# A change to a kernel

A Trainium2 kernel in Tile for eight cores. Each change is traced through the code before it is run; then its result is given, and at the end why.

## The inputs

From the reference program:

~~~python
kernel_name = 'mk_seq_postln_d1_jaxref_r8_03d467'
~~~

The reference program's inputs, by name, type and shape, before any split over the cores:

~~~text
L0_attn_x: bfloat16 [1, 2048, 128]
L0_attn_W_in: bfloat16 [784, 128]
L0_attn_dt_W: bfloat16 [16, 16]
L0_attn_dt_b: bfloat16 [16]
L0_attn_A_log: bfloat16 [16]
L0_attn_D_param: bfloat16 [16]
L0_attn_W_out: bfloat16 [128, 128]
L0_attn_norm_w: bfloat16 [128]
L0_ffn_keys: bfloat16 [16, 128]
L0_ffn_w1: bfloat16 [16, 512, 128]
L0_ffn_b1: bfloat16 [16, 512]
L0_ffn_w2: bfloat16 [16, 128, 512]
L0_ffn_b2: bfloat16 [16, 128]
L0_ffn_rw: bfloat16 [16, 128]
L0_ffn_rb: bfloat16 [16]
~~~

## The kernel

This version passes the check below.

~~~python
import math
import numpy as np
import ml_dtypes
from concourse import mybir
import concourse.bass as bass
BF = mybir.dt.bfloat16
F32 = mybir.dt.float32
ACTF = mybir.ActivationFunctionType
ALU = mybir.AluOpType
AX = mybir.AxisListType
SH = ("core_a", "core_b", "hbm")
def input_shard_spec():
    return {
        "L0_attn_x": (None, SH, None),
        "L0_ffn_w1": (SH, None, None),
        "L0_ffn_w2": (SH, None, None),
        "L0_ffn_b1": (SH, None),
    }
def _consts():
    k = np.arange(128)[:, None]
    t = np.arange(128)[None, :]
    same = (k // 64) == (t // 64)
    i64 = np.arange(64)[None, :]
    ident = (k == t).astype(np.float32)
    tst = (same & (k > t)).astype(np.float32)
    tst128 = (k > t).astype(np.float32)
    ublk = (same & (k <= t)).astype(np.float32)
    cent = ident - 1.0 / 128
    mneg = np.where(i64 < (k % 64), -30000.0, 0.0).astype(np.float32)
    tri = ((k % 64) <= i64).astype(np.float32)
    bd = ((k // 16) == (i64 // 8)).astype(np.float32)
    lo = (k[:, 0] < 64).astype(np.float32)
    on, ze = np.ones(128, np.float32), np.zeros(128, np.float32)
    ind = np.stack([lo, on, on, on, ze, ze, ze, lo, on, lo], 1)
    cb = np.concatenate([tst, tst128, ublk, cent, mneg, tri, bd, ind], 1).astype(ml_dtypes.bfloat16)
    pres = ident.copy()
    pres[:, 127] = -1.0
    pres[127, :] = 0.0
    nh = np.full((128, 2), -0.5, np.float32)
    cf = np.concatenate([ident, pres, nh], 1).astype(np.float32)
    return cb, cf
def kernel(tc, ins, outs):
    nc = tc.nc
    V, S, P, T = nc.vector, nc.scalar, nc.gpsimd, nc.tensor
    x_d, win_d, dtw_d = ins["L0_attn_x"], ins["L0_attn_W_in"], ins["L0_attn_dt_W"]
    cb_np, cf_np = _consts()
    cb_d = nc.inline_tensor(cb_np, name="cbk")
    cf_d = nc.inline_tensor(cf_np, name="cfk")
    G = [list(range(8))]
    pid = V.partition_id()
    C128 = 1.0 / math.sqrt(128.0)
    with tc.sbuf_pool(name="sb", bufs=1) as sb, tc.psum_pool(name="ps", bufs=1) as ps, \
            tc.sbuf_pool(name="sh", bufs=12) as shp, tc.manual_schedule():
        def st(shape, dt, name):
            return sb.tile(shape, dt, name=name)
        def bk(k, dt=F32):
            return ps.tile([128, 512 if dt == F32 else 1024], dt, name="b%d" % k, tag="b%d" % k)
        xb = st([128, 2, 128], BF, "xb")
        wn = st([128, 6, 128], BF, "wn")
        wl = st([16, 128], BF, "wl")
        dtw = st([16, 16], BF, "dtw")
        cb = st([128, 714], BF, "cb")
        cf = st([128, 258], F32, "cf")
        wo = st([128, 128], BF, "wo")
        dtb = st([1, 16], BF, "dtb")
        ad = st([1, 32], BF, "ad")
        nw = st([128, 1], BF, "nw")
        keys = st([16, 128], BF, "keys")
        rw = st([16, 128], BF, "rw")
        rb = st([16, 1], BF, "rb")
        b2 = st([16, 128], BF, "b2")
        w1n = st([128, 2, 512], BF, "w1n")
        w2n = st([128, 2, 512], BF, "w2n")
        b1 = st([128, 2, 4], BF, "b1")
        ident = st([128, 128], BF, "ident")
        ones = st([128, 512], BF, "ones")
        wall = st([128, 2, 8, 1024], BF, "wall")
        wmine = st([128, 2, 1024], BF, "wmine")
        rx = st([128, 9, 18], F32, "rx")
        tx = st([128, 18], F32, "tx")
        gout = st([128, 2, 8, 128], BF, "gout")
        fin = st([128, 256], BF, "fin")
        u1 = st([128, 2, 132], F32, "u1")
        acc = st([128, 2, 132], F32, "acc")
        xpf = st([128, 2, 128], F32, "xpf")
        wTe = st([128, 256], BF, "wTe")
        wTo = st([128, 256], BF, "wTo")
        nc.sync.dma_start(out=xb[:], in_=x_d[0].rearrange("(t p) d -> p t d", p=128))
        nc.sync.dma_start(out=dtw[:], in_=dtw_d[:, :])
        nc.sync.dma_start(out=wl[:], in_=win_d[768:784])
        nc.sync.dma_start(out=wn[:, 0:4], in_=win_d[0:512].rearrange("(t p) d -> p t d", p=128))
        V.memset(ones[:], 1.0)
        P.dma_start(out=dtb[:], in_=ins["L0_attn_dt_b"][:].unsqueeze(0))
        P.dma_start(out=ad[:, 0:16], in_=ins["L0_attn_A_log"][:].unsqueeze(0))
        P.memset(ident[:], 0.0)
        P.affine_select(out=ident[:], in_=ident[:], compare_op=ALU.not_equal, fill=1.0, base=0, pattern=[[-1, 128]], channel_multiplier=1)
        P.dma_start(out=ad[:, 16:32], in_=ins["L0_attn_D_param"][:].unsqueeze(0))
        nc.sync.dma_start(out=keys[:], in_=ins["L0_ffn_keys"][:, :])
        nc.sync.dma_start(out=rw[:], in_=ins["L0_ffn_rw"][:, :])
        nc.sync.dma_start(out=wn[:, 4:6], in_=win_d[512:768].rearrange("(t p) d -> p t d", p=128))
        nc.sync.dma_start(out=cb[:], in_=cb_d[:, :])
        nc.sync.dma_start(out=w1n[:], in_=ins["L0_ffn_w1"].rearrange("e (p t) d -> p e (t d)", p=128))
        nc.sync.dma_start(out=b1[:], in_=ins["L0_ffn_b1"].rearrange("e (p t) -> p e t", p=128))
        nc.sync.dma_start(out=w2n[:], in_=ins["L0_ffn_w2"].rearrange("e d f -> d e f"))
        nc.sync.dma_start(out=nw[:], in_=ins["L0_attn_norm_w"][:].unsqueeze(1))
        nc.sync.dma_start(out=wo[:], in_=ins["L0_attn_W_out"][:, :])
        nc.sync.dma_start(out=rb[:], in_=ins["L0_ffn_rb"][:].unsqueeze(1))
        nc.sync.dma_start(out=cf[:], in_=cf_d[:, :])
        nc.sync.dma_start(out=b2[:], in_=ins["L0_ffn_b2"][:, :])
        S.preload_act_table_set("natural_log_exp_and_others")
        tst, tst128, ublk, cent = (cb[:, 128 * j:128 * (j + 1)] for j in range(4))
        mneg, tri, bdm = (cb[:, 512 + 64 * j:512 + 64 * (j + 1)] for j in range(3))
        ind = [cb[:, 704 + 5 * t:709 + 5 * t] for t in range(2)]
        identf, pres = cf[:, 0:128], cf[:, 128:256]
        nhalf = cf[:, 256:258]
        V.memset(wTe[:], 0.0)
        V.memset(wTo[:], 0.0)
        V.memset(rx[:, 0, :], 0.0)
        step = st([128, 17], F32, "step")
        V.memset(step[:, 0:9], 1.0)
        V.memset(step[:, 9:17], 0.0)
        before = st([128, 9], F32, "before")
        after = st([128, 9], F32, "after")
        V.tensor_copy(before[:], step[:, bass.ds(8 - pid, 9)])
        V.tensor_scalar(after[:], before[:], -1.0, 1.0, ALU.mult, ALU.add)
        V.memset(u1[:, :, 128:129], math.sqrt(128e-5))
        epsr = st([1, 2], BF, "epsr")
        e_hi = float(ml_dtypes.bfloat16(math.sqrt(128e-6) * (1 - 2.0 ** -8)))
        V.memset(epsr[:, 0:1], e_hi)
        V.memset(epsr[:, 1:2], math.sqrt(128e-6 - e_hi * e_hi))
        V.memset(xpf[:, :, 127:128], 1.0)
        def busy(t_, n, w=128):
            for _ in range(n):
                T.matmul(t_[:, 0:w], ones[:, 0:128], ones[:, 0:w], start=True, stop=True)
        scr = bk(6)
        busy(scr, 4, 512)
        xt2 = bk(2, BF)
        T.transpose(xt2[:16, 0:16], dtw[:], ident[:16, :16])
        dtwT = st([16, 16], BF, "dtwT")
        V.tensor_copy(dtwT[:], xt2[:16, 0:16])
        xt = bk(0, BF)
        for t in range(2):
            T.transpose(xt[:, 128 * t:128 * (t + 1)], xb[:, t, :], ident[:])
        xT = st([128, 256], BF, "xT")
        V.tensor_copy(xT[:], xt[:, 0:256])
        dp = bk(3)
        T.matmul(dp[:, 0:16], wl[:], dtwT[:], start=True, stop=True)
        wdt = st([128, 16], BF, "wdt")
        V.tensor_copy(wdt[:], dp[:, 0:16])
        cctx = tc.collective(replica_groups=G, shared_outs=[wall[:], rx[:], gout[:]], sems=8)
        cc = cctx.__enter__()
        dp = bk(7)
        dtp = dp[:, 0:32]
        bc = bk(4)
        sk = dict(skip_group_check=True)
        busy(scr, 1)
        T.matmul(dtp, ones[0:1, 0:128], dtb[:].unsqueeze(1).to_broadcast([1, 2, 16]), start=True, stop=False, **sk)
        busy(scr, 1)
        for t in range(2):
            T.matmul(dtp[:, 16 * t:16 * t + 16], xT[:, 128 * t:128 * t + 128], wdt[:], start=False, stop=(t == 1), **sk)
        na = st([128, 32], F32, "na")
        S.activation(na[:], dtp, ACTF.Abs)
        ee = st([128, 32], F32, "ee")
        S.activation(ee[:], na[:], ACTF.Exp, scale=-1.0)
        ll = st([128, 32], F32, "ll")
        S.activation(ll[:], ee[:], ACTF.Ln, bias=1.0)
        w0p = bk(5, BF)
        for j in range(4):
            T.transpose(w0p[:, 128 * j:128 * (j + 1)], wn[:, j, :], ident[:])
        busy(scr, 4)
        T.matmul(bc[:, 0:32], ones[0:1, 0:128], ad[:], start=True, stop=True)
        wT = st([128, 512], BF, "wT")
        posA = st([128, 16], F32, "posA")
        S.activation(posA[:], bc[:, 0:16], ACTF.Exp)
        dt = st([128, 32], F32, "dt")
        V.scalar_tensor_tensor(dt[:], dtp, 0.0, ll[:], ALU.max, ALU.add)
        V.tensor_copy(wT[:], w0p[:, 0:512])
        dA = st([128, 2, 16], BF, "dA")
        V.scalar_tensor_tensor(dA[:], dt[:].rearrange("p (t h) -> p t h", t=2), -1.0,
                               posA[:].unsqueeze(1).to_broadcast([128, 2, 16]), ALU.mult, ALU.mult)
        dAf = dA[:].rearrange("p t h -> p (t h)")
        Db = st([128, 16], F32, "Db")
        S.copy(Db[:], bc[:, 16:32])
        ksq = st([16, 128], F32, "ksq")
        nk = st([16, 1], F32, "nk")
        S.activation(ksq[:], keys[:], ACTF.Square, accum_out=nk[:])
        busy(scr, 3)
        nat = [bk(1), bk(2)]
        bnat = st([128, 2, 256], BF, "bnat")
        o1 = bk(4)
        T.matmul(nat[0][:], xT[:, 0:128], wT[:], start=True, stop=True)
        T.matmul(o1[:, 0:16], tst128, dA[:, 0], start=True, stop=False)
        T.matmul(o1[:, 0:16], ones[:, 0:128], dA[:, 1], start=False, stop=True)
        T.matmul(o1[:, 16:48], tst128, dAf, start=True, stop=True)
        T.matmul(o1[:, 48:80], tst, dAf, start=True, stop=True)
        T.matmul(nat[1][:], xT[:, 128:256], wT[:], start=True, stop=True)
        k2 = st([16, 128], F32, "k2")
        k3 = st([16, 128], F32, "k3")
        P.tensor_tensor(k2[:], keys[:], keys[:], ALU.add)
        P.tensor_tensor(k2[:], k2[:], rw[:], ALU.add)
        P.tensor_scalar(k3[:], k2[:], k2[:, 127:128], None, ALU.subtract)
        dAr = st([128, 2, 16, 16], BF, "dAr")
        for t in range(2):
            P.tensor_copy(dAr[:, t], dA[:, t, :].unsqueeze(2).to_broadcast([128, 16, 16]))
        def rep(t, g):
            return dAr[:, t, 8 * g:8 * g + 8, :].rearrange("p h n -> p (h n)")
        w1p = bk(6, BF)
        for j in range(2):
            T.transpose(w1p[:, 128 * j:128 * (j + 1)], wn[:, 4 + j, :], ident[:])
        cwv = w1p[:, 0:256].rearrange("p (h n) -> p h n", n=16)
        wev = wTe[:].rearrange("p (h n) -> p h n", n=16)
        wov = wTo[:].rearrange("p (h n) -> p h n", n=16)
        dp2 = bk(7)
        for g in range(2):
            for t in range(2):
                T.matmul(dp2[:, 5 * g:5 * g + 5], rep(t, g), ind[t], start=(t == 0), stop=(t == 1))
        clp = bk(3)
        for g in range(2):
            for t in range(2):
                T.matmul(clp[:, 256 * g + 128 * t:256 * g + 128 * t + 128], rep(t, g), ublk, start=True, stop=True)
        de = st([128, 5, 16], F32, "de")
        S.activation(de[:].rearrange("p v h -> p (v h)"), o1[:, 0:80], ACTF.Exp)
        S.copy(bnat[:, 1], nat[1][:, 256:512])
        dec = st([128, 2, 5], F32, "dec")
        dpv = dp2[:, 0:10].rearrange("p (g c) -> p g c", g=2)
        S.activation(tx[:, 0:2], dpv[:, :, 3], ACTF.Exp)
        S.activation(dec[:], dpv, ACTF.Exp)
        R = st([128, 2, 4, 4, 64], BF, "R")
        def mkR(eng, t, a):
            hd = dA[:, t, :].rearrange("p (g a r) -> p a g r", g=2, a=4)[:, a]
            eng.tensor_tensor(R[:, t, a].rearrange("p (g r) i -> p g r i", g=2), tri.unsqueeze(1).unsqueeze(1).to_broadcast([128, 2, 2, 64]),
                              hd.unsqueeze(3).to_broadcast([128, 2, 2, 64]), ALU.mult)
        mkR(V, 0, 0)
        V.tensor_copy(bnat[:, 0], nat[0][:, 256:512])
        for a in range(3):
            mkR(P, 1, a)
        w127 = [st([128, 4], BF, f"w127{e}") for e in range(2)]
        w1v = [w1n[:, e].rearrange("p (t d) -> p t d", t=4) for e in range(2)]
        for e in range(2):
            P.tensor_scalar(w127[e][:], w1v[e][:, :, 127], -1.0, None, ALU.mult)
            P.tensor_copy(w1v[e][:, :, 127], b1[:, e])
        sc = st([128, 5, 16], F32, "sc")
        dtv = dt[:].rearrange("p (t h) -> p t h", t=2)
        V.tensor_tensor(sc[:, 0:1], de[:, 0:1], dtv[:, 0:1], ALU.mult)
        V.tensor_tensor(sc[:, 1:5].rearrange("p (s t) h -> p s t h", s=2), de[:, 1:5].rearrange("p (s t) h -> p s t h", s=2),
                        dtv.unsqueeze(1).to_broadcast([128, 2, 2, 16]), ALU.mult)
        wx = [st([128, 128], BF, f"wx{j}") for j in range(5)]
        def mkwx(eng, out, src, scal):
            eng.tensor_tensor(out.rearrange("p (h q) -> p h q", h=16), src.rearrange("p (h q) -> p h q", h=16),
                              scal.unsqueeze(2).to_broadcast([128, 16, 8]), ALU.mult)
        mkwx(V, wx[0][:], nat[0][:, 0:128], sc[:, 0])
        mkwx(V, wx[2][:], nat[1][:, 0:128], sc[:, 2])
        el = st([128, 2, 256], BF, "el")
        S.activation(el[:].rearrange("p g t -> p (g t)"), clp[:], ACTF.Exp)
        scr = bk(5)
        busy(scr, 4)
        sp = bk(0)
        for g in range(2):
            for i, (t, v) in enumerate([(0, 0), (1, 2)]):
                T.matmul(sp[:, 64 * g:64 * g + 64], bnat[:, t, 128 * g:128 * g + 128], wx[v][:, 64 * g:64 * g + 64], start=(i == 0), stop=(i == 1))
        V.tensor_copy(wev[:, 0::2], cwv[:, 0::2])
        V.tensor_copy(wov[:, 1::2], cwv[:, 1::2])
        wTc = st([128, 256], BF, "wTc")
        tm = st([128, 2, 64], F32, "tm")
        V.tensor_tensor(tm[:], sp[:, 0:128].rearrange("p (g c) -> p g c", g=2), bdm.unsqueeze(1).to_broadcast([128, 2, 64]), ALU.mult)
        V.tensor_reduce(tx[:, 2:18].rearrange("p (g q) -> p g q", g=2), tm[:].rearrange("p g (h q) -> p g q h", h=8), axis=AX.X, op=ALU.add)
        n1 = cc.remote_dma_broadcast_einops(rx[:, 1:9, :], tx[:], remote_sem=cc.sems[1], repeat="R p f -> S p R f")
        cc.wait_inc(cc.sems[1], n1, acquire=[rx[:]])
        sk = dict(skip_group_check=True)
        bt = st([128, 2, 256], BF, "bt")
        cm = st([128, 2, 2, 256], BF, "cm")
        xz = st([128, 2, 256], BF, "xz")
        wx0 = st([128, 2, 128], BF, "wx0")
        wTD = st([128, 128], BF, "wTD")
        clo = st([128, 2, 256], BF, "clo")
        cco = st([128, 2, 256], BF, "cco")
        hb = st([128, 4, 2, 64], BF, "hb")
        Sx, Ls, cbs = [], [], {}
        def decay(a, k):
            d = bk(k)
            T.matmul(d[:], ident[:], mneg.unsqueeze(1).to_broadcast([128, 8, 64]), start=True, stop=False)
            for t in range(2):
                T.matmul(d[:, 256 * t:256 * t + 256], tst, R[:, t, a].rearrange("p h i -> p (h i)"), start=False, stop=(t == 1))
            return d
        def decay_exp(a, d):
            L = st([128, 512], BF, f"L{a}")
            S.activation(L[:], d[:], ACTF.Exp)
            Ls.append(L)
        def scores(a, k):
            d = bk(k)
            for t in range(2):
                for c in range(2):
                    for g in range(2):
                        tok = 128 * t + 64 * c
                        T.matmul(d[64 * c:64 * c + 64, 256 * t + 128 * g:256 * t + 128 * g + 128],
                                 bt[32 * a:32 * a + 32, g, tok:tok + 64], cm[32 * a:32 * a + 32, :, g, tok:tok + 64],
                                 start=True, stop=True)
            cbs[a] = d
        def smul(a):
            s_ = st([128, 512], BF, f"S{a}")
            V.tensor_tensor(s_[:], cbs[a][:], Ls[a][:], ALU.mult)
            Sx.append(s_)
        def prep_w1(e, k):
            hw = bk(k)
            for t in range(4):
                T.matmul(hw[:, 128 * t:128 * t + 128], w1v[e][:, t], ident[:], start=True, stop=False, **sk)
                T.matmul(hw[0:127, 128 * t:128 * t + 128], w127[e][:, t:t + 1].to_broadcast([128, 127]), ident[:], start=False, stop=True, **sk)
            return hw
        def prep_w2(e, k):
            hw = bk(k)
            for t in range(4):
                T.matmul(hw[:, 128 * t:128 * t + 128], w2n[:, e, t:512:4], cent, start=True, stop=True)
            return hw
        def prep_out(e, u, hw):
            S.copy(wmine[:, e, 512 * u:512 * u + 512], hw[:])
        def send(e, u):
            f = slice(512 * u, 512 * u + 512)
            sem = cc.sems[2 + 2 * e + u]
            n = cc.remote_dma_broadcast_einops(wall[:, e, :, f], wmine[:, e, f], remote_sem=sem, repeat="R p f -> S p R f")
            cc.wait_inc(sem, n, acquire=[wall[:, e, :, f]])
        bp = bk(4)
        for g in range(2):
            T.matmul(bp[:, 256 * g:256 * g + 256], wT[:, 256 + 128 * g:256 + 128 * g + 128], xT[:], start=True, stop=True)
        S.copy(bt[:].rearrange("p g t -> p (g t)"), bp[:])
        d0 = decay(0, 3)
        cq = [bk(6), bk(7)]
        for q, w_ in enumerate([wTe, wTo]):
            for g in range(2):
                T.matmul(cq[q][:, 256 * g:256 * g + 256], w_[:, 128 * g:128 * g + 128], xT[:], start=True, stop=True)
            S.copy(cm[:, q].rearrange("p g t -> p (g t)"), cq[q][:])
        V.tensor_copy(wTc[:], w1p[:, 0:256])
        mkR(V, 0, 1)
        mkwx(V, wx[1][:], nat[0][:, 0:128], sc[:, 1])
        mkwx(V, wx[3][:], nat[0][:, 0:128], sc[:, 3])
        mkwx(V, wx[4][:], nat[1][:, 0:128], sc[:, 4])
        for t in range(2):
            S.copy(xz[:, t], nat[t][:, 0:256])
        mkR(V, 0, 2)
        mkR(P, 1, 3)
        mkR(P, 0, 3)
        sa = st([128, 2, 8, 9], F32, "sa")
        sT = st([128, 16, 9], F32, "sT")
        sH = st([128, 16, 9], F32, "sH")
        am = st([128, 2, 9], F32, "am")
        P.tensor_tensor(am[:], rx[:, :, 0:2].rearrange("p r g -> p g r"), before[:].unsqueeze(1).to_broadcast([128, 2, 9]), ALU.mult)
        P.tensor_tensor(am[:], am[:], after[:].unsqueeze(1).to_broadcast([128, 2, 9]), ALU.add)
        P.tensor_copy(sa[:], am[:].unsqueeze(2).to_broadcast([128, 2, 8, 9]))
        P.tensor_tensor(sT[:], rx[:, :, 2:18].rearrange("p q c -> p c q"), before[:].unsqueeze(1).to_broadcast([128, 16, 9]), ALU.mult)
        zc = st([128, 2, 128], BF, "zc")
        wp = prep_w1(0, 4)
        lp = bk(5)
        for g in range(2):
            gs = slice(64 * g, 64 * g + 64)
            T.matmul(lp[:, 128 + 64 * g:192 + 64 * g], bnat[:, 0, 128 * g:128 * g + 128], wx[1][:, gs], start=True, stop=True)
        for g in range(2):
            gs = slice(64 * g, 64 * g + 64)
            T.matmul(lp[:, 64 * g:64 + 64 * g], bnat[0:64, 0, 128 * g:128 * g + 128], wx[3][0:64, gs], start=True, stop=True)
            T.matmul(lp[:, 256 + 64 * g:320 + 64 * g], bnat[0:64, 1, 128 * g:128 * g + 128], wx[4][0:64, gs], start=True, stop=True)
        cfull = bk(0)
        for g in range(2):
            T.matmul(cfull[:, 256 * g:256 * g + 256], wTc[:, 128 * g:128 * g + 128], xT[:], start=True, stop=True)
        V.tensor_tensor(hb[:, 0:3].rearrange("p c g q -> p (c g) q"), lp[:, 0:384].rearrange("p (k q) -> p k q", q=64),
                        bdm.unsqueeze(1).to_broadcast([128, 6, 64]), ALU.mult)
        prep_out(0, 0, wp)
        send(0, 0)
        mkwx(P, wTD[:], wT[:, 0:128], Db[:])
        for t in range(2):
            mkwx(P, wx0[:, t], xz[:, t, 0:128], dtv[:, t])
        decay_exp(0, d0)
        d1 = decay(1, 6)
        decay_exp(1, d1)
        scores(1, 7)
        scores(0, 4)
        V.tensor_tensor(clo[:].rearrange("p g t -> p (g t)"), cfull[:], el[:].rearrange("p g t -> p (g t)"), ALU.mult)
        V.tensor_scalar(zc[:], xz[:, :, 128:256], -80.0, None, ALU.max)
        d2 = decay(2, 1)
        decay_exp(2, d2)
        scores(2, 2)
        d3 = decay(3, 3)
        V.tensor_tensor_scan(sH[:].rearrange("p c q -> p (c q)"), sa[:].rearrange("p g c q -> p (g c q)"), sT[:].rearrange("p c q -> p (c q)"), 0.0, ALU.mult, ALU.add)
        smul(0)
        scores(3, 4)
        th = st([128, 2, 128], F32, "th")
        S.activation(th[:], zc[:], ACTF.Exp, scale=-1.0)
        decay_exp(3, d3)
        S.activation(th[:], th[:], ACTF.Ln, bias=1.0)
        S.activation(th[:], th[:], ACTF.Exp, scale=-1.0)
        P.tensor_copy(cco[:, :, 0:64], clo[:, :, 0:64])
        for g in range(2):
            P.tensor_tensor(cco[:, g, 64:256].rearrange("p (c i) -> p c i", c=3), clo[:, g, 64:256].rearrange("p (c i) -> p c i", c=3),
                            dec[:, g, 0:3].unsqueeze(2).to_broadcast([128, 3, 64]), ALU.mult)
        nwf = st([128, 1], F32, "nwf")
        P.tensor_copy(nwf[:], nw[:])
        P.tensor_tensor(k3[:, 127:128], rb[:], nk[:], ALU.subtract)
        for g in range(2):
            V.scalar_tensor_tensor(hb[:, 3, g], hb[:, 1, g], dec[:, g, 4:5], hb[:, 2, g], ALU.mult, ALU.add)
        hin = st([128, 2, 64], BF, "hin")
        V.tensor_tensor(hin[:].rearrange("p g (h q) -> p g h q", h=8), bdm.rearrange("p (h q) -> p h q", h=8).unsqueeze(1).to_broadcast([128, 2, 8, 8]),
                        sH[:, :, 8].rearrange("p (g q) -> p g q", g=2).unsqueeze(2).to_broadcast([128, 2, 8, 8]), ALU.mult)
        smul(1)
        smul(2)
        smul(3)
        sz = st([128, 2, 128], F32, "sz")
        for t in range(2):
            P.tensor_tensor(sz[:, t], th[:, t], xz[:, t, 128:256], ALU.mult)
        yp = [bk(5), bk(0)]
        def skip(t):
            T.matmul(yp[t][:, 128:130], ones[0:1, 0:128], epsr[:], start=True, stop=True, **sk)
            T.matmul(yp[t][:, 0:128], xT[:, 128 * t:128 * t + 128], wTD[:], start=True, stop=False, **sk)
            for c in range(max(1, 2 * t), 2 * t + 2):
                q = c % 2
                for g in range(2):
                    T.matmul(yp[t][64 * q:64 * q + 64, 64 * g:64 * g + 64], clo[:, g, 64 * c:64 * c + 64], hb[:, [0, 1, 3][c - 1], g, :],
                             start=False, stop=False, **sk)
        def carry(t):
            for g in range(2):
                T.matmul(yp[t][:, 64 * g:64 * g + 64], cco[:, g, 128 * t:128 * t + 128], hin[:, g, :], start=False, stop=False, **sk)
        def intra(t, a):
            for q in range(2):
                for g in range(2):
                    for r in range(2):
                        h = 8 * g + 2 * a + r
                        off = 256 * t + 128 * g + 64 * r
                        T.matmul(yp[t][64 * q:64 * q + 64, 8 * h:8 * h + 8],
                                 Sx[a][64 * q:64 * q + 64, off:off + 64], wx0[64 * q:64 * q + 64, t, 8 * h:8 * h + 8],
                                 start=False, stop=(a == 3 and q == 1 and g == 1 and r == 1), **sk)
        y2 = st([128, 2, 128], BF, "y2")
        yT = st([128, 2, 128], BF, "yT")
        sq = st([128, 2, 132], F32, "sq")
        ms = st([128, 2], F32, "ms")
        rr = st([128, 2], F32, "rr")
        ss = st([128, 2], F32, "ss")
        rs = st([128, 2], F32, "rs")
        xfb = st([128, 256], BF, "xfb")
        xff = st([128, 256], F32, "xff")
        kT = st([128, 16], F32, "kT")
        def ysq(t):
            S.activation(sq[:, t, 0:130], yp[t][:, 0:130], ACTF.Square, scale=C128, accum_out=ms[:, t:t + 1])
            P.tensor_tensor(rr[:, t:t + 1], ms[:, t:t + 1], nhalf[:, 0:1], ALU.pow)
        def ygate(t):
            V.tensor_tensor(y2[:, t], yp[t][:, 0:128], sz[:, t], ALU.mult)
        ao = {}
        xfp = {}
        def ytr(t):
            yt = bk(3 + t, BF)
            T.transpose(yt[:, 0:128], y2[:, t], ident[:])
            V.tensor_copy(yT[:, t], yt[:, 0:128])
        def proj(t):
            ao[t] = bk(2 - t)
            T.matmul(ao[t][:, 0:128], yT[:, t], woT[:], start=True, stop=True)
        def ln1(t):
            V.scalar_tensor_tensor(u1[:, t, 0:128], ao[t][:, 0:128], rr[:, t:t + 1], xc[:, t], ALU.mult, ALU.add)
            V.scalar_tensor_tensor(sq[:, t, 0:129], u1[:, t, 0:129], 1.0 / 128, u1[:, t, 0:129], ALU.mult, ALU.mult, accum_out=ss[:, t:t + 1])
            P.tensor_tensor(rs[:, t:t + 1], ss[:, t:t + 1], nhalf[:, 0:1], ALU.pow)
        def ln1x(t):
            V.tensor_scalar(xpf[:, t, 0:127], u1[:, t, 0:127], rs[:, t:t + 1], None, ALU.mult)
            xfp[t] = bk(3 + t)
            T.transpose(xfp[t][:, 0:128], xpf[:, t], identf)
        wp = prep_w2(0, 1)
        prep_out(0, 1, wp)
        send(0, 1)
        skip(0)
        intra(0, 0)
        intra(0, 1)
        carry(0)
        intra(0, 2)
        intra(0, 3)
        wxp = bk(6)
        T.matmul(wxp[:, 0:128], wo[:], cent, start=True, stop=True)
        for t in range(2):
            T.matmul(wxp[:, 128 + 128 * t:256 + 128 * t], xT[:, 128 * t:128 * t + 128], cent, start=True, stop=True)
        T.transpose(wxp[:, 384:400], k3[:], identf[:16, :16])
        ysq(0)
        ygate(0)
        woT = st([128, 128], BF, "woT")
        V.tensor_scalar(woT[:], wxp[:, 0:128], nwf[:], None, ALU.mult)
        xc = st([128, 2, 128], F32, "xc")
        S.copy(xc[:].rearrange("p t d -> p (t d)"), wxp[:, 128:384])
        S.copy(kT[:], wxp[:, 384:400])
        S.preload_act_table_set("gelu_and_others")
        ytr(0)
        skip(1)
        proj(0)
        for a in range(4):
            intra(1, a)
            if a == 1:
                carry(1)
        wp = prep_w1(1, 6)
        ln1(0)
        ygate(1)
        ysq(1)
        prep_out(1, 0, wp)
        ln1x(0)
        ytr(1)
        V.tensor_copy(xfb[:, 0:128], xfp[0][:, 0:128])
        S.copy(xff[:, 0:128], xfp[0][:, 0:128])
        wp = prep_w2(1, 5)
        proj(1)
        prep_out(1, 1, wp)
        ln1(1)
        send(1, 0)
        send(1, 1)
        units = [(h, r, j) for h in range(2) for j in range(2) for r in range(8)]
        NU = len(units)
        AHEAD = 9
        DONE0 = 23
        hid = {}
        def mm1p(i):
            s, r, j = units[i]
            hp = bk([1, 2, 6, 3, 4][i % 5])
            for t in range(4):
                T.matmul(hp[:, 128 * t:128 * t + 128], wall[:, s, r, 128 * t:128 * t + 128], xfb[:, 128 * j:128 * j + 128], start=True, stop=True)
            hid[i] = (shp.tile([128, 512], BF, name="hs"), hp)
        def mm1a(i):
            S.activation(hid[i][0][:], hid[i][1][:], ACTF.Gelu)
        def mm1(i):
            mm1p(i)
            mm1a(i)
        gate = st([128, 2, 16], F32, "gate")
        ops = {}
        def mm2p(i):
            s, r, j = units[i]
            if i < 4:
                op = ops[0][0] if i else bk(0)
                f = 128 * i
            else:
                op, f = bk([5, 0][i % 2]), 0
            for t in range(4):
                T.matmul(op[:, f:f + 128], hid[i][0][:, 128 * t:128 * t + 128], wall[:, s, r, 512 + 128 * t:512 + 128 * t + 128], start=(t == 0), stop=(t == 3))
            ops[i] = (op, f)
        def mm2v(i):
            s, r, j = units[i]
            e = 2 * r + s
            op, f = ops[i]
            if i in (0, 8):
                V.tensor_scalar(acc[:, j, 0:128], op[:, f:f + 128], gate[:, j, e:e + 1], None, ALU.mult)
            else:
                V.scalar_tensor_tensor(acc[:, j, 0:128], op[:, f:f + 128], gate[:, j, e:e + 1], acc[:, j, 0:128], ALU.mult, ALU.add)
        def mm2(i):
            mm2p(i)
            mm2v(i)
        lg_ps = bk(7)
        m8 = st([128, 2, 8], F32, "m8")
        lz = st([128, 2, 16], F32, "lz")
        tg = st([128, 2, 16], F32, "tg")
        mk = st([128, 2, 16], F32, "mk")
        den = st([128, 2, 16], F32, "den")
        num = st([128, 2, 16], F32, "num")
        rec = st([128, 2, 16], F32, "rec")
        gb = st([128, 2, 16], BF, "gb")
        gsum = st([128, 2], F32, "gsum")
        def logits(j):
            T.matmul(lg_ps[:, 16 * j:16 * j + 16], xff[:, 128 * j:128 * j + 128], kT[:], start=True, stop=True)
        def route_a(j):
            lg = lg_ps[:, 16 * j:16 * j + 16]
            V.max(m8[:, j], lg)
            V.tensor_tensor(lz[:, j], lg, m8[:, j, 0:1].to_broadcast([128, 16]), ALU.subtract)
            V.tensor_tensor(mk[:, j], lg, m8[:, j, 3:4].to_broadcast([128, 16]), ALU.is_ge)
            S.activation(tg[:, j], lz[:, j], ACTF.Tanh, scale=0.5)
        def route_b(j):
            V.tensor_scalar(den[:, j], tg[:, j], -1.0, 1.0, ALU.mult, ALU.add)
            V.reciprocal(rec[:, j], den[:, j])
            V.scalar_tensor_tensor(num[:, j], tg[:, j], 1.0, mk[:, j], ALU.add, ALU.mult)
            V.tensor_tensor(gate[:, j], num[:, j], rec[:, j], ALU.mult)
        def route_c(j):
            V.tensor_copy(gb[:, j], gate[:, j])
            V.tensor_reduce(gsum[:, j:j + 1], gate[:, j], axis=AX.X, op=ALU.add)
            V.tensor_scalar(acc[:, j, 128:129], gsum[:, j:j + 1], math.sqrt(128e-5), None, ALU.mult)
        b2m = st([16, 1], F32, "b2m")
        b2c = st([16, 128], BF, "b2c")
        V.tensor_reduce(b2m[:], b2[:], axis=AX.X, op=ALU.add)
        V.tensor_scalar(b2m[:], b2m[:], 1.0 / 128, None, ALU.mult)
        V.tensor_scalar(b2c[:], b2[:], b2m[:], None, ALU.subtract)
        gT = st([16, 256], BF, "gT")
        mm1p(0)
        logits(0)
        mm1p(1)
        mm1a(0)
        route_a(0)
        mm1a(1)
        ln1x(1)
        V.tensor_copy(xfb[:, 128:256], xfp[1][:, 0:128])
        S.copy(xff[:, 128:256], xfp[1][:, 0:128])
        mm1(2)
        route_b(0)
        mm1(3)
        logits(1)
        mm1(4)
        route_a(1)
        mm1(5)
        route_b(1)
        for i in range(6, AHEAD):
            mm1(i)
        for j in range(2):
            route_c(j)
        s2 = st([128, 2], F32, "s2")
        rs2 = st([128, 2], F32, "rs2")
        def ln_square(j):
            V.scalar_tensor_tensor(sq[:, j, 0:129], acc[:, j, 0:129], 1.0 / 128, acc[:, j, 0:129], ALU.mult, ALU.mult, accum_out=s2[:, j:j + 1])
            P.tensor_tensor(rs2[:, j:j + 1], s2[:, j:j + 1], nhalf[:, 0:1], ALU.pow)
        def ln_out(j):
            V.tensor_scalar(fin[:, 128 * j:128 * j + 128], acc[:, j, 0:128], rs2[:, j:j + 1], None, ALU.mult)
            n = cc.remote_dma_broadcast_einops(gout[:, j], fin[:, 128 * j:128 * j + 128], remote_sem=cc.sems[6 + j], repeat="R p f -> S p R f")
            cc.wait_inc(cc.sems[6 + j], n, acquire=[gout[:, j]])
            nc.sync.dma_start(out=outs[0][0].rearrange("(r t p) d -> p t r d", r=8, p=128)[:, j], in_=gout[:, j])
        for i in range(NU):
            mm2p(i)
            if i >= 3:
                for k in ([0, 1, 2, 3] if i == 3 else [i]):
                    mm2v(k)
            if i == 5:
                gtp = bk(7, BF)
                for j in range(2):
                    T.transpose(gtp[:16, 128 * j:128 * j + 128], gb[:, j, :], ident[:])
                V.tensor_copy(gT[:], gtp[:16, 0:256])
            if i == 8:
                r_ps = bk(7)
                for j in range(2):
                    T.matmul(r_ps[:, 128 * j:128 * j + 128], xff[:, 128 * j:128 * j + 128], pres, start=True, stop=True)
                    T.matmul(r_ps[:, 256 + 128 * j:384 + 128 * j], gT[:, 128 * j:128 * j + 128], b2c[:], start=True, stop=True)
            if i in (10, 12):
                j = (i - 10) // 2
                V.tensor_tensor(acc[:, j, 0:128], r_ps[:, 256 + 128 * j:384 + 128 * j], acc[:, j, 0:128], ALU.add)
                V.scalar_tensor_tensor(acc[:, j, 0:128], r_ps[:, 128 * j:128 * j + 128], gsum[:, j:j + 1], acc[:, j, 0:128], ALU.mult, ALU.add)
            if i + AHEAD < NU:
                mm1(i + AHEAD)
            if i == DONE0:
                ln_square(0)
            if i == DONE0 + 2:
                ln_out(0)
        ln_square(1)
        ln_out(1)
        cctx.__exit__(None, None, None)
~~~

## The check

Each version is built for the chip and then run in the instruction-level simulator with its race detector on. The run must end, and the outputs must be finite and agree with the reference within bounds. A version can fail by a data race, a semaphore race, a deadlock, NaN or inf, wrong values, a read of memory that it has not written, or a refusal by the build. The simulator fills memory that was never written with NaN and refuses most reads of bytes that still belong to an earlier tile. Tile gives a tile its slot at its first write; tiles of one tag take their slots in the order in which the code first writes them, while other ready work may be reordered; a deadlock over slots is found when the kernel is built.

## Change 1, to the kernel above

~~~diff
--- before.py
+++ after.py
@@ -463,12 +463,12 @@
         intra(0, 0)
         intra(0, 1)
         carry(0)
-        intra(0, 2)
-        intra(0, 3)
         wxp = bk(6)
         T.matmul(wxp[:, 0:128], wo[:], cent, start=True, stop=True)
         for t in range(2):
             T.matmul(wxp[:, 128 + 128 * t:256 + 128 * t], xT[:, 128 * t:128 * t + 128], cent, start=True, stop=True)
+        intra(0, 2)
+        intra(0, 3)
         T.transpose(wxp[:, 384:400], k3[:], identf[:16, :16])
         ysq(0)
         ygate(0)
@@ -497,12 +497,11 @@
         wp = prep_w2(1, 5)
         proj(1)
         prep_out(1, 1, wp)
-        ln1(1)
         send(1, 0)
         send(1, 1)
         units = [(h, r, j) for h in range(2) for j in range(2) for r in range(8)]
         NU = len(units)
-        AHEAD = 9
+        AHEAD = 4
         DONE0 = 23
         hid = {}
         def mm1p(i):
@@ -520,11 +519,7 @@
         ops = {}
         def mm2p(i):
             s, r, j = units[i]
-            if i < 4:
-                op = ops[0][0] if i else bk(0)
-                f = 128 * i
-            else:
-                op, f = bk([5, 0][i % 2]), 0
+            op, f = bk([5, 0][i % 2]), 0
             for t in range(4):
                 T.matmul(op[:, f:f + 128], hid[i][0][:, 128 * t:128 * t + 128], wall[:, s, r, 512 + 128 * t:512 + 128 * t + 128], start=(t == 0), stop=(t == 3))
             ops[i] = (op, f)
@@ -578,21 +573,13 @@
         mm1a(0)
         route_a(0)
         mm1a(1)
+        ln1(1)
+        mm1(2)
+        route_b(0)
         ln1x(1)
+        mm1(3)
         V.tensor_copy(xfb[:, 128:256], xfp[1][:, 0:128])
         S.copy(xff[:, 128:256], xfp[1][:, 0:128])
-        mm1(2)
-        route_b(0)
-        mm1(3)
-        logits(1)
-        mm1(4)
-        route_a(1)
-        mm1(5)
-        route_b(1)
-        for i in range(6, AHEAD):
-            mm1(i)
-        for j in range(2):
-            route_c(j)
         s2 = st([128, 2], F32, "s2")
         rs2 = st([128, 2], F32, "rs2")
         def ln_square(j):
@@ -605,22 +592,30 @@
             nc.sync.dma_start(out=outs[0][0].rearrange("(r t p) d -> p t r d", r=8, p=128)[:, j], in_=gout[:, j])
         for i in range(NU):
             mm2p(i)
-            if i >= 3:
-                for k in ([0, 1, 2, 3] if i == 3 else [i]):
-                    mm2v(k)
-            if i == 5:
+            mm2v(i)
+            if i == 0:
+                logits(1)
+            if i == 1:
+                route_a(1)
+            if i == 2:
+                route_b(1)
+            if i in (3, 4):
+                route_c(i - 3)
+            if i == 6:
                 gtp = bk(7, BF)
                 for j in range(2):
                     T.transpose(gtp[:16, 128 * j:128 * j + 128], gb[:, j, :], ident[:])
                 V.tensor_copy(gT[:], gtp[:16, 0:256])
-            if i == 8:
+            if i == 9:
                 r_ps = bk(7)
                 for j in range(2):
                     T.matmul(r_ps[:, 128 * j:128 * j + 128], xff[:, 128 * j:128 * j + 128], pres, start=True, stop=True)
                     T.matmul(r_ps[:, 256 + 128 * j:384 + 128 * j], gT[:, 128 * j:128 * j + 128], b2c[:], start=True, stop=True)
-            if i in (10, 12):
-                j = (i - 10) // 2
+            if i in (11, 13):
+                j = (i - 11) // 2
                 V.tensor_tensor(acc[:, j, 0:128], r_ps[:, 256 + 128 * j:384 + 128 * j], acc[:, j, 0:128], ALU.add)
+            if i in (12, 14):
+                j = (i - 12) // 2
                 V.scalar_tensor_tensor(acc[:, j, 0:128], r_ps[:, 128 * j:128 * j + 128], gsum[:, j:j + 1], acc[:, j, 0:128], ALU.mult, ALU.add)
             if i + AHEAD < NU:
                 mm1(i + AHEAD)
~~~

### Trace

1. Hunks in order.
 - Hunk 1 moves `intra(0, 2)` and `intra(0, 3)` after the first three `wxp` matmuls. It touches banks b5 (`yp[0]`) and b6 (`wxp`).
 - Hunk 2 removes `ln1(1)` from its place between `prep_out(1, 1, wp)` and `send(1, 0)`, and sets `AHEAD` from 9 to 4. It touches `ao[1]`, `u1`, `sq`, `ss`, `rs`.
 - Hunk 3 drops the packing of units 0 to 3 into one b0 tile. Every unit now takes `bk([5, 0][i % 2])`.
 - Hunk 4 puts `ln1(1)` after `mm1a(1)`, spreads `ln1x(1)` among `mm1(2)` and `mm1(3)`, and removes the early routing of j=1 and units 4 to 8.
 - Hunk 5 runs `mm2v(i)` on each trip, places `logits(1)`, `route_a(1)`, `route_b(1)` and `route_c` at trips 0 to 4, and moves `gtp` to 6, `r_ps` to 9 and the adds to 11 to 14.

2. Hunk 1. Does `wxp` meet its predecessor on b6? The previous b6 tile is `d1`, read by `decay_exp(1, d1)`, an earlier ScalarE instruction. The matmuls read `wo`, `cent` and `xT`, all loaded or copied long before. `intra` accumulates in b5 with `start=False`, and no other start on b5 falls between. `ysq(0)` and `ygate(0)` still follow `intra(0, 3)`. The move is harmless.

3. Hunk 2, removal of `ln1(1)`. It reads `ao[1][:, 0:128]`. `proj(t)` sets `ao[t] = bk(2 - t)`, so `ao[1]` is the tile on tag b1, one slot (`bufs=1`). Who takes b1 next? `mm1p(i)` uses `bk([1, 2, 6, 3, 4][i % 5])`, so unit 0 takes b1. In the base version `ln1(1)` stood before `mm1p(0)`. In the new version the order is `proj(1)`, `mm1p(0)`, `logits(0)`, `mm1p(1)`, `mm1a(0)`, `route_a(0)`, `mm1a(1)`, `ln1(1)`.

4. Does the new tile on b1 wait for the late reader? The tile gets its slot at its first write, and `ao[1]` is released only after all its accessors, of which the VectorE `scalar_tensor_tensor` in `ln1(1)` is the last. So the first matmul of `mm1p(0)` waits on that VectorE instruction. A late reader need not be fatal by itself. The base code has one: `w1p` on b6 is read by `V.tensor_copy(wTc[:], w1p[:, 0:256])`, written after the matmuls into `cq[0]`, also b6. There VectorE reaches the copy without needing anything later from TensorE, so the wait can be met. The question is whether VectorE can reach `ln1(1)` in the same manner.

5. VectorE's sequence before `ln1(1)`: `ln1(0)`, `ygate(1)`, the xpf scaling in `ln1x(0)`, the yT copy, the `xfb` copy, `b2m` and `b2c`, then `route_a(0)`. That last begins with `V.max(m8[:, j], lg)` on `lg_ps[:, 0:16]`, written by `logits(0)`. `logits(0)` is a TensorE matmul placed after `mm1p(0)`.
 - TensorE: `mm1p(0)` waits for release of `ao[1]`, and `logits(0)` sits behind it.
 - VectorE: `route_a(0)` waits for `logits(0)`, and `ln1(1)` sits behind it.
 The whole kernel is under `tc.manual_schedule()`, whose plain meaning is that each engine keeps the written order; the Trainium skill says TensorE completes matmuls in program order and only pulls weight loads ahead, and that VectorE's queue is strict FIFO. With those orders the four instructions form a closed ring.

6. Could something open the ring? Only a scheduler that moves `ln1(1)` ahead of `route_a(0)`, or `logits(0)` ahead of `mm1p(0)`. Both moves respect data: `ln1(1)` needs `ao[1]`, `rr`, `xc`, and `logits(0)` needs `xff` and `kT`. The `manual_schedule` context argues against either, but its implementation is not printed. `mm1p(0)` also waits on `wall[:, 0, 0]` through the earlier `send(0, 0)`, which is unrelated to the ring.

7. Other b-tags. Unit 1 takes b2, where `ao[0]` was read by `ln1(0)` earlier. Unit 2 takes b6, where the `prep_w1(1, 6)` tile was read by `prep_out(1, 0, wp)`. Unit 3 takes b3, where `xfp[0]` was copied to `xfb` and `xff` earlier. Unit 4, now on trip 0, takes b4, and `xfp[1]` is copied before the loop. None of these waits on anything later.

8. Hunk 3. Trip 0 takes b5, trip 1 b0, trip 2 b5. The first b5 tile follows `prep_w2(1, 5)`, read by `prep_out(1, 1, wp)`. b0 follows `yp[1]`, read by `ygate(1)` and `ysq(1)`. Trip 2 waits for `mm2v(0)`, which needs `gate[:, 0]` from `route_b(0)`, placed before the loop. On trip 31 (b0), `mm2v(29)` releases it. This is sound.

9. Hunk 5 values. Units 0 to 7 have j=0 and units 8 to 15 j=1. `gate[:, 1]` is made on trip 2, before trip 8 needs it. `route_c(0)` at 3 and `route_c(1)` at 4 precede `gtp` at 6, which reads `gb`; b7 was last read by `route_a(1)` on trip 1. `r_ps` on trip 9 follows the `gT` copy. The adds at 11/12 for j=0 and 13/14 for j=1 come after the initial `tensor_scalar` at 0 and 8. `ln_square(0)` at 23 is after the last j=0 unit. `acc[:, :, 128:129]` is written in `route_c`. `mm1(8)` on trip 4 reads `xfb[:, 128:256]`, copied before the loop. `hs` tiles live at most about five deep against 12. Values would match if the run got there.

10. Weighing. The one fault is the ring of step 5: `mm1p(0)` on b1 → `ln1(1)` → `route_a(0)` → `logits(0)` → `mm1p(0)`. It is certain if written order is kept per engine, and is of the kind found when the kernel is built. Nothing else would come earlier. The forecast is a deadlock over the b1 slot, with some doubt left by the unprinted scheduler.

Verdict before the run: it deadlocks (chance of passing: 10 in 100).

### Result

The version deadlocked.

~~~text
concourse.bass_interp.DeadlockException: Deadlock detected!
Tile b1_639 (needed by I-640, InstMatmult from kernel.py::511) is waiting for a slot of tag 'b1' (without tag= or offset=, a tile's tag is its name) of pool 'ps' (bufs=1); all of that tag's slots are held by b1_615.
If the tiles on a line above must be live at the same time, raise bufs= for their tag or give some of them another tag.
Core 0, ins I-641, InstMatmult from kernel.py::511 deadlocked waiting for instruction I-640, InstMatmult from kernel.py::511 to start in instruction I-641
Core 0, ins I-642, InstMatmult from kernel.py::511 deadlocked waiting for instruction I-641, InstMatmult from kernel.py::511 to start in instruction I-642
Core 0, ins I-645, InstMatmult from kernel.py::548 deadlocked waiting for instruction I-643, InstMatmult from kernel.py::511 to start in instruction I-645
Core 0, ins I-647, InstMatmult from kernel.py::511 deadlocked waiting for instruction I-645, InstMatmult from kernel.py::548 to start in instruction I-647
Core 0, ins I-649, InstMatmult from kernel.py::511 deadlocked waiting for instruction I-648, InstMatmult from kernels/tile_own_a
~~~

## Trying a fix

Step 5 found this ring. `I-640` is the first matmul of `mm1p(0)`, needing `b1_639`; `b1_615` is `ao[1]`, and `I-645` is `logits(0)`. The message is cut. VectorE must reach `ln1(1)` before `route_a(0)`; swapping them keeps it after `mm1p(0)` and `mm1a(0)`.

~~~diff
--- before.py
+++ after.py
@@ -572,7 +572,7 @@
         mm1p(1)
         mm1a(0)
+        ln1(1)
         route_a(0)
         mm1a(1)
-        ln1(1)
         mm1(2)
         route_b(0)
~~~

`ln1(1)` then needs only `proj(1)`, `rr` and `xc`, all produced by earlier instructions, so it frees b1 for `mm1p(0)`, and `logits(0)` can follow. The late reader resembles the `w1p` case in the base. The later b5, b0 and b7 handovers need no later VectorE work, and four units ahead fit the twelve `hs` slots. A second fault hidden in the never-reached loop is the remaining risk, and a small one. Chance of passing: 92 in 100.

The patched version passed the check.

The run confirms that the ring is gone, with no second fault behind it; the patched version was not run on a chip. The patch cures the fault for the check and gives up only the placing of `ln1(1)` behind `route_a(0)`. The cause's "must reach `ln1(1)` before `route_a(0)`" is too strong: by the code, `logits(0)` written ahead of `mm1p(0)` would open the ring as well, though no run tested that.

## Why change 1 failed

The pool has `bufs=1`, so a new tile on a tag takes its slot only when all the old tile's accessors have run; for `ao[1]` the last is its reader in `ln1(1)`. Such a wait can be met unless that reader, or something ahead of it on its own engine, needs the new tile's first write or work queued after it, directly or through another engine. The rule comes from the code and the message. Before the change `ln1(1)` stood ahead of both `mm1p(0)` and `route_a(0)`, which protected these lines.

On a chip. The build stops while the instructions are being ordered, so no program exists and nothing reaches a chip.

The trace in hindsight. Steps 3 to 5 decided it. Step 7 holds for units 1 to 4, which it lists; it leaves out unit 5, which returns to b1 on trip 1 and waits only for `mm1a(0)`, which is earlier. Step 6 left open whether a scheduler could break the ring, since the implementation of `manual_schedule` is not printed; the deadlock settles that none did. Steps 2, 8 and 9, on the moved `wxp` matmuls, the banks of `mm2p`, the gates and the moved adds, are supported by the patched version, which keeps those lines and passed, though no run tested any of those hunks alone.

To carry over. When the last reader of a one-slot PSUM tile is moved later on its engine, find the next tile of that tag and check that neither the reader nor anything ahead of it on its engine needs that tile's first write or an instruction queued behind it, directly or through another engine.
